# A change to a kernel

A Trainium2 kernel in raw Bass. Each change is traced through the code before it is run; then its result is given, and at the end why.

## The inputs

From the reference program:

~~~python
kernel_name = 'mk_gps_d1_gnn_r8_c30f04'
~~~

The reference program's inputs, by name, type and shape:

~~~text
x: float32 [1250, 512]
src: int32 [20000]
dst: int32 [20000]
L0_gnn_eps: float32 []
L0_gnn_W1: float32 [512, 1024]
L0_gnn_b1: float32 [1024]
L0_gnn_g1: float32 [1024]
L0_gnn_be1: float32 [1024]
L0_gnn_W2: float32 [1024, 512]
L0_gnn_b2: float32 [512]
L0_gnn_g2: float32 [512]
L0_gnn_be2: float32 [512]
L0_mix_Wq: float32 [512, 512]
L0_mix_bq: float32 [512]
L0_mix_Wk: float32 [512, 512]
L0_mix_bk: float32 [512]
L0_mix_Wv: float32 [512, 512]
L0_mix_bv: float32 [512]
L0_mix_Wp: float32 [512, 512]
L0_mix_bp: float32 [512]
L0_ffn_hash_proj: float32 [4, 512, 64]
L0_ffn_W1: float32 [64, 512, 256]
L0_ffn_W2: float32 [64, 256, 512]
~~~

## The kernel

This version passes the check below. Parts that the changes do not touch are left out, as marked.

~~~python
import concourse.bass as bass
from concourse import mybir
from contextlib import ExitStack
import math
F32 = mybir.dt.float32
I32 = mybir.dt.int32
U32 = mybir.dt.uint32
BF16 = mybir.dt.bfloat16
F16 = mybir.dt.float16
F32R = mybir.dt.float32r
ALU = mybir.AluOpType
ACT = mybir.ActivationFunctionType
AX = mybir.AxisListType
N = 1250
NT = 10
D = 512
HID = 1024
NE = 20000
ET = 157
WIN = 28
WMAX, KSLOT = 44, 960
OHG = 4
SPREAD = 15
BATCH = [(0, 1), (1, 3), (3, 6), (6, 10)]
NX, NY = 6, 4
CH = [(0, 418), (418, 416), (834, 416)]
NEXP = 64
CAP = 156
FILL = 10
def rows(i):
    return min(128, N - 128 * i)
def window(t, m):
    a, b = 128 * t, min(128 * (t + m), NE)
    sigma = math.sqrt(128 * m) * N * max(a + b, 256) / (NE * NE)
    return 2 * math.ceil((N * (b * b - a * a) / (NE * NE) + 2 + 6 * sigma) / 2)
# ... lines 36 to 48 left out
GRP = edge_groups()
NG = len(GRP)
def front_schedule():
    due = []
    def at(t, *step):
        due.append((t, len(due), step))
    begin, pair, unit, turn = 12.0, 6.0, 2.7, 1.5
    spent = 0
    at(11.2, "prep", 0)
    at(17.0, "prep", 1)
# ... lines 59 to 67 left out
    for q, (a, b) in enumerate(BATCH):
        at(8.3 + 1.7 * (b - 1) + 0.5, "sq", q)
        at(8.3 + 1.7 * (b - 1) + 0.9, "rr", q)
    for i in range(NT):
        k = begin + pair * i
        xt = k - (3.0 if i else 1.5)
        at(xt - 1.2, "xn", i)
        at(xt, "xt", i)
        at(xt + 1, "xtc", i)
        for q in range(4):
            at(k + pair * q / 8, "kmm", i, q)
            at(k + pair * (1.45 + q / 8), "gmm", i, q)
        at(k + pair / 2 + 0.3, "kadd", i)
        at(k + pair / 2 + 1.2, "kexp", i)
        at(k + pair / 2 + 2.4, "phi", i)
        at(k + pair / 2 + 3.2, "xh", i)
    done = begin + pair * (NT + 0.95)
    at(done + 0.1, "ks")
    at(done + 0.2, "gts")
    at(done + 0.9, "ksc")
# ... lines 88 to 96 left out
    for c in range(3):
        base = first + 10 * turn * c
        for i in range(NT):
            if c == 0:
                at(base + turn * i - 1.7, "xl", i)
            at(base + turn * i - 2.0, "conv", c, i)
            at(base + turn * i, "agg", c, i)
        zb = base + (3.5 if c else 2.5)
# ... lines 105 to 132 left out
GROUPS = [(0, 4), (4, 8), (8, NT)]
ARGMAX = [(0, 3), (3, 6), (6, 8), (8, NT)]
def route_order():
    order = [("lgp", i) for i in range(5)]
    for i in range(NT):
        order += [("lgp", i)] if i >= 5 else []
        order += [("lgt", i), ("lgc", i)]
        order += [("am", q) for q, (_, e) in enumerate(ARGMAX) if e == i + 1]
    for i in range(NT):
        order += [("rt", i), ("xac", i)]
    return order + [("pick",)]
def bank_plan(order):
    filled, plan = [0] * 8, {}
    def fill(key, *banks):
        for b in banks:
            filled[b] += 1
        plan[key] = [(b, filled[b]) for b in banks]
    mix, nb = 0, 0
    for step in order:
        kind = step[0]
# ... lines 153 to 172 left out
        elif kind in ("flag", "z"):
# ... lines 174 to 176 left out
        elif kind in ("m", "p"):
# ... lines 178 to 196 left out
    for step in expert_order():
# ... lines 198 to 200 left out
def expert_order():
    order = [("tr", 0)]
    for r in range(32):
        order += [("tr", r + 1)] if r + 1 < 32 else []
        order.append(("up", r))
        order += [("down", r - 1)] if r >= 2 else []
        order.append(("hid", r))
        order += [("down", 0)] if r == 0 else []
    return order + [("down", 31)]
def gnn_mix_moe(nc, x_in, edg_in, chk_in, wcol_in, low_in, w1g, w2g, wqkvp, hp_in, vec_in, brow_in, cst_in, we_in, out):
    xn_d = nc.dram_tensor("xn_rows", [N, D], F32, kind="Internal").ap()
    xx_d = nc.dram_tensor("xx_rows", [N, D], F32, kind="Internal").ap()
    y_d = nc.dram_tensor("y_rows", [2 * N, D], F32, kind="Internal").ap()
    with ExitStack() as ctx:
        def sb(name, shape, dt=F32):
            return ctx.enter_context(nc.sbuf_tensor(name, shape, dt))
        def sem(name):
            return ctx.enter_context(nc.semaphore("s_" + name))
        mm, transpose = nc.tensor.matmul, nc.tensor.transpose
        V, A, G = nc.vector, nc.scalar, nc.gpsimd
        SPLIT, END = 20240, 44204
        cuts = [0, 5000, 10000, SPLIT, 27896, 32896, 36992, END]
        with ExitStack() as names:
            ROUND = [names.enter_context(nc.sbuf_tensor(f"ROUND_{q}", [128, cuts[q + 1] - cuts[q]], F32R))
                     for q in range(len(cuts) - 1)]
        BIG1 = sb("BIG1", [128, SPLIT])
        BIG2 = sb("BIG2", [128, END - SPLIT])
        def big(first, size):
            return BIG1[:, first:first + size] if first < SPLIT else BIG2[:, first - SPLIT:first - SPLIT + size]
        def rounded(first, size):
            q = max(k for k in range(len(ROUND)) if cuts[k] <= first)
            return ROUND[q][:, first - cuts[q]:first - cuts[q] + size]
        def by(ap, k):
            return ap.rearrange("p (k n) -> p k n", k=k)
        XA = sb("XA", [128, NT, D])
        CST = sb("CST", [128, 743])
        VEC = sb("VEC", [128, 45])
        XG4 = sb("XG4", [128, D])
        KSUM = sb("KSUM", [128, D])
        KVB = sb("KVB", [128, 4, 128])
        KSB = sb("KSB", [128, 4, 128])
        KS32 = sb("KS32", [128, 4, 32])
        EDG = sb("EDG", [128, 2, ET], I32)
        LOROW = sb("LOROW", [1, NG], I32)
        FLAG = sb("FLAG", [1, 4])
        FLAGI = sb("FLAGI", [1, 4], I32)
        EST = sb("EST", [128, 4])
        DC = sb("DC", [128, 2])
        IC = sb("IC", [128, 2], I32)
        ST = sb("ST", [128, NT, 6])
        MV = sb("MV", [128, NT, 2])
        RR = sb("RR", [128, NT])
        NM = sb("NM", [128, NT])
        RP1 = sb("RP1", [128, NT])
        BST = sb("BST", [128, 2, 3, 6])
        BMV = sb("BMV", [128, 2, 8])
        NBQ = sb("NBQ", [128, 4])
        BQ1 = sb("BQ1", [128, 4])
        OPE = sb("OPE", [128, 1])
        EPS = sb("EPS", [128, 1])
        TRIB = sb("TRIB", [128, 128], BF16)
        ONEB = sb("ONEB", [128, 128], BF16)
        TIDX = sb("TIDX", [128, 32], I32)
        SCIDX = sb("SCIDX", [128, 32], I32)
        PS = ctx.enter_context(nc.psum_tensor("PS", [128, 8, 512], F32))
        IDN = CST[:, 0:128]
        TRI = CST[:, 128:256]
        IOTA = CST[:, 256:544]
        BD = CST[:, 544:672]
        VAL = CST[:, 672:682]
        AID = CST[:, 682:702]
        ONE = CST[:, 742:743]
        b1, g1, be1 = VEC[:, 0:8], VEC[:, 8:16], VEC[:, 16:24]
        b2, g2, be2, bq = VEC[:, 24:28], VEC[:, 28:32], VEC[:, 32:36], VEC[:, 36:40]
        bv = VEC[:, 41:45]
        XT0, XN0, AT0, QT0, KK0, TM0, RW0, BR0, OH0 = 0, 10000, 20240, 27896, 32896, 34944, 36992, 41088, 42112
        XT, HTL, HTH = by(big(XT0, 5000), 4), by(rounded(XT0, 5000), 4), by(rounded(XT0 + 5000, 5000), 4)
        HTHf = HTH.bitcast(F32)
        XN, XNL, XNH = by(big(XN0, 5120), NT), by(rounded(XN0, 5120), NT), by(rounded(XN0 + 5120, 5120), NT)
        XNHf, XNLf = XNH.bitcast(F32), XNL.bitcast(F32)
        AT16 = by(big(AT0, 6250).bitcast(F16), NT)
        ATR = [rounded(AT0 + 6400 + 418 * s, 418) for s in range(3)]
        QT = by(big(QT0, 5000), 4)
        QZL, QZH = by(rounded(QT0, 5000), 4), by(rounded(RW0, 5000), 4)
        QZHf = QZH.bitcast(F32)
        GTS = by(big(KK0, 2048), 4)
        TMP = by(big(TM0, 2048), 4)
        WV = by(big(TM0, 2048), 4)
        WK, WQ = by(big(RW0, 2048), 4), by(big(RW0 + 2048, 2048), 4)
        PHI = [TMP[:, 0, :], TMP[:, 2, :], big(KK0, 512), big(KK0 + 512, 512)]
        BK, BP = big(BR0, 512), KSB[:, :, :].rearrange("p r e -> p (r e)")
        KEYOH = by(big(XT0 + 5000, OHG * KSLOT // 2).bitcast(F16), OHG)
        SRCOH = big(XT0 + 7240, OHG * 256).bitcast(F16).rearrange("p (g m w) -> p g m w", g=OHG, m=4)
        KEYF, SMF, NSM = (big(XT0 + 8264 + ET * q, ET) for q in range(3))
        IOTA16 = big(XT0 + 5000 + OHG * KSLOT // 2, NT * WMAX // 2).bitcast(F16)
        DIF = by(big(XT0 + 8884, 512).bitcast(F16), 8)
        WP = by(big(OH0, 2048), 4)
        CHK, WCOL = by(big(KK0, 2 * ET).bitcast(I32), 2), big(KK0 + 3 * ET, ET)
        SELB = big(XT0 + 9868, 128)
        KBI, REL, ORD = (big(XT0 + 9396 + ET * q, ET) for q in range(3))
        FRWi = big(KK0 + 2 * ET, ET)[0:1, :].bitcast(I32)
        ZR = [XG4[:, 0:418], KVB[:, :, :].rearrange("p r e -> p (r e)")[:, 0:418], XG4[:, 0:418]]
        ML, MH = by(rounded(AT0, 2048), 4), by(rounded(AT0 + 2048, 2048), 4)
# ... lines 304 to 314 left out
        HPX = by(big(XT0 + 5000, 1028), 4)
        HP = HPX[:, :, 0:256]
        ZERO = KVB[:, :, :].rearrange("p r e -> p (r e)")
        XNF = XN
        GXW = big(TM0, 512)
        OHW = big(TM0 + 512, 256)
        IOTAW = IOTA[:, 0:250]
        TM2 = by(big(40720, 2048), 4)
        RB = big(42768, 1152)
        RT = big(XT0, 4608)
        LG = big(41232, 2560).rearrange("p (a e) -> p a e", a=4 * NT)
        WIN1, WIN2 = (big(43792 + 160 * q, 160).rearrange("p (i a b) -> p i a b", i=NT, a=4) for q in range(2))
        IOTB, REV = big(44112, 32).bitcast(BF16), big(44144, 32).bitcast(BF16)
        AHL = big(44176, 20).bitcast(BF16)
        AHI, ALO = AHL[:, 0:20], AHL[:, 20:40]
        S1 = big(18316, 1924)
        off = [0]
        def scr(n):
            off[0] += n
            return S1[:, off[0] - n:off[0]]
        IOTAQ = scr(64).bitcast(F16)
        BEFORE = scr(16).rearrange("p (a b) -> p a b", a=4)
        SAME = scr(20)
        MX, IR, RANK = scr(40), scr(40), scr(40)
        PICK = scr(80).rearrange("p (i k h) -> p i k h", i=NT, k=2)
        REST = scr(20)
        SEL = scr(10).bitcast(BF16)
        SELI, ODDI = scr(20).bitcast(I32), scr(20).bitcast(I32)
        ODD, SIGN, BASE, PAIR = scr(20), scr(20), scr(20), scr(20)
        RAW, POSf, QS = scr(20), scr(20), scr(20)
        NM2, RSTD, VHX = scr(NT), scr(32), scr(32)
        BSX = scr(12).rearrange("p (j a) -> p j a", j=2)
        MVX = scr(4).rearrange("p (j a) -> p j a", j=2)
        SHX, NWT = scr(2).bitcast(I32), scr(2)
        FIRST = scr(1)
        QP = scr(10).bitcast(F16)
        OHS = scr(320).bitcast(BF16).rearrange("p (i e) -> p i e", i=NT)
        EQB = scr(768).bitcast(BF16).rearrange("p (a e) -> p a e", e=NEXP)
        OHE = RT[:, 0:640].bitcast(BF16).rearrange("p (i k e) -> p i k e", i=NT, k=2)
        PRD = RT[:, 640:1920].rearrange("p (i k e) -> p i k e", i=NT, k=2)
        LQ = RT[:, 1920:3200].bitcast(BF16).rearrange("p (a q) -> p a q", a=20)
        RP, RPH, RPL = (RT[:, 3200 + 320 * q:3520 + 320 * q].bitcast(BF16).rearrange("p (a r) -> p a r", a=20)
                        for q in range(3))
        VIDX = RT[:, 4200:4264].rearrange("p (a r) -> p a r", a=2)
        XG = [TM2[:, 0, :], TM2[:, 1, :], TM2[:, 2, :], XG4[:, :], big(4608, D), big(5120, D)]
        HG = S1[:, 900:1412].rearrange("p (s d) -> p s d", s=2)
        HT = TM2[:, 3, :].rearrange("p (s d) -> p s d", s=2)
        XTT = [a[:, :, :].rearrange("p r e -> p (r e)") for a in (KSB, KVB)]
        YS = [RB[:, 0:512], RB[:, 512:1024], KSUM[:, :], big(4096, D)]
        YL = big(6028, 10240).rearrange("p (i a d) -> p i a d", i=NT, a=2)
        yv = y_d.rearrange("(t a) d -> t a d", a=2)
        ring = [big(q, 2048) for q in [6028, 8076, 14220, 16268, 10124, 12172, *range(20240, 38673, 2048)]]
        ring += [XA[:, 4 * q:4 * q + 4, :].rearrange("p i d -> p (i d)") for q in range(2)]
        ring += [big(0, 2048), big(2048, 2048)]
        NR = len(ring)
        NPR = NR // 2
        HALVED = [NPR, 31]
        def slot(e):
            return e if e < NR else slot(2 * ((e - NR) // 2) + (e - NR) % 2)
        order = front_schedule()
        plan = bank_plan(order)
        ro = expert_order()
        def at_of(key):
            return plan[key][0]
        full = [sem(f"full{b}") for b in range(8)]
        moved = [sem(f"moved{b}") for b in range(8)]
# ... lines 381 to 383 left out
        sd_w = {n: sem("d_w" + n) for n in "kvqp"}
        sd_we = [sem(f"d_we{q}") for q in range(NPR)]
        sd_half, sd_xx, sd_xal = sem("d_half"), sem("d_xx"), sem("d_xal")
# ... lines 387 to 391 left out
            sem(n) for n in ("pool", "key", "dif", "oh", "soa", "sod", "koh", "st", "sq", "rr", "xn", "xh", "xl", "res0",
                             "kr", "ke", "phi", "ksum", "g", "ope", "qr", "qe", "q", "atr",
                             "agg", "hth", "htl", "qz", "qzl", "kvt", "mh"))
        (s_link, s_w1h, s_w1s, s_w2s, s_nv, s_ns, s_nb, s_relu, s_h1h, s_h1s, s_xst, s_rstd, s_nm, s_sel, s_par, s_lgz, s_ohs, s_lq,
         s_tidx, s_res, s_most) = (
            sem(n) for n in ("link", "w1h", "w1s", "w2s", "nv", "ns", "nb", "relu", "h1h", "h1s", "xst", "rstd", "nm", "sel",
                             "par", "lgz", "ohs", "lq", "tidx", "res", "most"))
# ... lines 399 to 403 left out
        EX = big(20240, 2048)
# ... lines 405 to 410 left out
        IT, IS = big(26640, 1)[0:M2, :].bitcast(I32), big(26641, 1)[0:M2, :].bitcast(I32)
        DSTC, SRCC = EDG[:, 1, :], EDG[:, 0, :]
        NKEY = {"key": 1, "bad": 2, "flag": 3}
        TILES = [0] + [t + m for t, m, _ in GRP]
        SRC_ON_ACT = [g % 3 != 0 for g in range(NG)]
        def stored(sems, last, n):
            return [(sems[q % n], 16 * (q // n + 1)) for q in range(max(0, last - n + 1), last + 1)]
        def conv_free(j):
            if j % NT == NT - 1:
                b, use = plan["agg", j // NT][3]
                return full[b], use
            return s_agg, (j // NT) * (NT - 1) + j % NT + 1
        def end_of_experts(eng):
            eng.wait_ge(s_res, 1)
            b, use = at_of(("down", 31))
            eng.wait_ge(full[b], use)
            for sm, value in stored(sd_ys, 31, NY):
                eng.wait_ge(sm, value)
        def tensor(pe):
            def products(o, ah, al, bh, bl, first, last):
                mm(o, ah, bh, start=first, stop=False)
                mm(o, ah, bl, start=False, stop=False)
                return mm(o, al, bh, start=False, stop=last)
            def bank(key):
                b, use = at_of(key)
                if use > 1:
                    pe.wait_ge(moved[b], use - 1)
                return b, use
            for step in order:
                kind = step[0]
                if kind == "xt":
                    i, n = step[1], rows(step[1])
                    if i == 0:
                        pe.wait_ge(sd_cst, 16)
                    pe.wait_ge(s_xn, i + 1)
                    b, use = bank(step)
                    for k in range(4):
                        ins = transpose(PS[:, b, 128 * k:128 * k + n], XN[0:n, i, 128 * k:128 * k + 128], IDN[0:n, 0:n])
                    ins.then_inc(full[b], 1)
                elif kind == "kmm":
                    i, k = step[1:]
                    n, cs, (b, use) = rows(i), slice(128 * i, 128 * i + rows(i)), at_of(("k", i))
                    if k == 0:
                        bx, ux = at_of(("xt", i))
                        pe.wait_ge(moved[bx], ux)
                        if i == 0:
                            pe.wait_ge(sd_w["k"], 16)
                        bank(("k", i))
                    ins = mm(PS[0:n, b, :], XT[:, k, cs], WK[:, k, :], start=(k == 0), stop=(k == 3))
                    if k == 3:
                        ins.then_inc(full[b], 1)
                elif kind == "gmm":
                    i, k = step[1:]
                    n = rows(i)
                    if k == 0:
                        pe.wait_ge(s_phi, i + 1)
                    ins = mm(PS[:, 4 + k, :], XN[0:n, i, 128 * k:128 * k + 128], PHI[i % 4][0:n, :], start=(i == 0),
                             stop=(i == NT - 1))
                    if i == NT - 1:
                        b, use = plan["gts"][k]
                        ins.then_inc(full[b], 1)
                    elif k == 3:
                        ins.then_inc(s_g, 1)
                elif kind == "ks":
                    b, use = bank(step)
                    pe.wait_ge(s_ksum, NT)
                    mm(PS[:, b, :], KVB[:, 0, :], KSUM[:, :], start=True, stop=True).then_inc(full[b], 1)
                    b, use = plan[step][1]
# ... lines 479 to 494 left out
                    ins.then_inc(full[b], 1)
                elif kind == "qmm":
                    r, c, k = step[1:]
                    (o, w), (b, use) = CH[c], at_of(("q", r, c))
                    f = slice(128 * r, 128 * r + 128)
                    if k == 0:
                        if r == 0 and c == 0:
                            pe.wait_ge(sd_w["q"], 16)
                        bank(("q", r, c))
                    ins = mm(PS[:, b, 0:w], WQ[:, k, f], XT[:, k, o:o + w], start=(k == 0), stop=(k == 3))
                    if k == 3:
                        ins.then_inc(full[b], 1)
                elif kind == "z":
# ... lines 508 to 520 left out
                elif kind == "agg":
                    c, i = step[1:]
                    n, (o, w) = rows(i), CH[c]
                    j = NT * c + i
                    pe.wait_ge(s_atr, j + 1)
                    if c == 0:
                        pe.wait_ge(s_xl, i + 1)
                    for f4 in range(4):
                        b, use = plan["agg", c][f4]
                        f = slice(128 * f4, 128 * f4 + 128)
# ... lines 531 to 595 left out
            def rows_of_x(f):
                pe.wait_ge(s_res0, NT)
                for g, (a, e) in enumerate(GROUPS):
                    b, use = bank(("xat", f, g))
                    for i in range(a, e):
                        ins = transpose(PS[:, b, 128 * (i - a):128 * (i - a) + rows(i)], XA[0:rows(i), i, 128 * f:128 * f + 128],
                                        IDN[0:rows(i), 0:rows(i)])
                    ins.then_inc(full[b], 1)
# ... lines 604 to 718 left out
        def vector(dve):
            done = [0]
            def link(ins):
                done[0] += 1
                ins.then_inc(s_link, 1)
                dve.wait_ge(s_link, done[0])
# ... lines 725 to 729 left out
            for step in order:
# ... lines 731 to 821 left out
                                    ALU.add).then_inc(moved[b], 1)
                elif kind == "qphi":
                    r, c = step[1:]
                    o, w = CH[c]
                    dve.wait_ge(s_qe, 4 * c + r + 1)
                    V.tensor_tensor(QT[:, r, o:o + w], QT[:, r, o:o + w], TMP[:, 2 * (r % 2) + 1, 0:w],
                                    ALU.max).then_inc(s_q, 1)
                elif kind == "xl":
                    i, n = step[1], rows(step[1])
                    dve.wait_ge(s_xh, i + 1)
                    if i < NT - 1:
                        dve.wait_ge(s_g, i + 1)
                    else:
                        b, use = plan["gts"][3]
                        dve.wait_ge(full[b], use)
                    V.tensor_tensor(XNL[0:n, i, :], XN[0:n, i, :], XNHf[0:n, i, :], ALU.subtract).then_inc(s_xl, 1)
                elif kind == "zr":
                    c = step[1]
                    b, use = at_of(("z", c))
                    dve.wait_ge(full[b], use)
                    if c == 2:
                        for bb, ub in plan["zb", 0]:
                            dve.wait_ge(full[bb], ub)
                    V.reciprocal(ZR[c][:, 0:CH[c][1]], PS[:, b, 0:CH[c][1]]).then_inc(moved[b], 1)
                elif kind == "flagd":
                    b, use = at_of(("flag",))
# ... lines 848 to 858 left out
                elif kind == "qzl":
# ... lines 860 to 862 left out
                    V.tensor_tensor(QZL[:, r, o:o + w], QT[:, r, o:o + w], QZHf[:, r, o:o + w],
                                    ALU.subtract).then_inc(s_qzl, 1)
                elif kind == "ht":
                    f, c = step[1:]
                    (b, use), (o, w) = plan["agg", c][f], CH[c]
                    dve.wait_ge(s_ope, 3)
                    dve.wait_ge(full[b], use)
                    V.scalar_tensor_tensor(XT[:, f, o:o + w], XT[:, f, o:o + w], OPE[:, 0:1], PS[:, b, 0:w], ALU.mult,
                                           ALU.add).then_inc(moved[b], 1)
                elif kind == "htl":
# ... lines 873 to 875 left out
                    V.tensor_tensor(HTL[:, f, o:o + w], XT[:, f, o:o + w], HTHf[:, f, o:o + w],
                                    ALU.subtract).then_inc(s_htl, 1)
                elif kind == "kvd":
                    b, use = at_of(("kvt",))
# ... lines 880 to 895 left out
                elif kind == "ml":
                    r, (b, use) = step[1], at_of(("m", step[1]))
                    dve.wait_ge(s_mh, r + 1)
                    V.tensor_tensor(ML[:, r, :], PS[:, b, :], MHf[:, r, :], ALU.subtract).then_inc(moved[b], 1)
                elif kind == "pa":
                    i, n, (b, use) = step[1], rows(step[1]), at_of(("p", step[1]))
                    dve.wait_ge(full[b], use)
                    V.scalar_tensor_tensor(XA[0:n, i, :], XA[0:n, i, :], RP1[0:n, i:i + 1], PS[0:n, b, :], ALU.mult,
                                           ALU.add).then_inc(moved[b], 1)
                elif kind == "w1l":
                    t = step[1]
                    dve.wait_ge(s_w1h, t + 1)
                    V.tensor_tensor(W1L[:, t, :], W1[:, t, :], W1Hf[:, t, :], ALU.subtract).then_inc(s_w1s, 1)
            def residual(i):
                n, (b, use) = rows(i), at_of(("p", i))
                dve.wait_ge(moved[b], use)
                V.scalar_tensor_tensor(XA[0:n, i, :], XA[0:n, i, :], NM[0:n, i:i + 1], BP[0:n, :], ALU.add,
                                       ALU.add).then_inc(s_res0, 1)
# ... lines 914 to 942 left out
            def add_x(f):
                for g, (a, e) in enumerate(GROUPS):
                    o, w = 128 * a, min(128 * e, N) - 128 * a
                    b, use = at_of(("xat", f, g))
                    dve.wait_ge(full[b], use)
                    dve.wait_ge(s_relu, 9 + f if f < 3 else 12 + g)
                    V.tensor_tensor(H2[:, f, o:o + w], H2[:, f, o:o + w], PS[:, b, 0:w], ALU.add).then_inc(moved[b], 1)
# ... lines 950 to 1048 left out
            def spread(p):
                for j in range(2):
                    r = 2 * p + j
                    dve.wait_ge(sd_xg[r % NX], 16 * (r // NX + 1))
                    V.bn_stats(BSX[:, j, :], XG[r % NX]).then_inc(s_xst, 1)
                    dve.wait_ge(s_xst, r + 1)
                    ins = V.bn_aggr(MVX[:, j, :], BSX[:, j, :])
                link(ins)
                link(V.tensor_scalar(VHX[:, 2 * p:2 * p + 2], MVX[:, :, 1], 1e-5, 0.5, ALU.add, ALU.mult))
            def root(p):
                v, y = VHX[:, 2 * p:2 * p + 2], RSTD[:, 2 * p:2 * p + 2]
                link(V.tensor_scalar(SHX, v.bitcast(I32), 1, None, ALU.arith_shift_right))
                link(V.tensor_scalar(y.bitcast(I32), SHX, -1.0, float(0x5f3759df - 2 ** 22 - 2 ** 31), ALU.mult, ALU.add))
                for q in range(3):
                    link(V.tensor_tensor(NWT, y, y, ALU.mult))
                    link(V.tensor_tensor(NWT, NWT, v, ALU.mult))
                    ins = V.scalar_tensor_tensor(y, NWT, 1.5, y, ALU.subtract, ALU.mult)
                    if q < 2:
                        link(ins)
                ins.then_inc(s_rstd, 1)
# ... lines 1069 to 1103 left out
        def scalar(act):
            act.dma_start(CST[:, :], cst_in[:, 0:743]).then_inc(sd_cst, 16)
            act.dma_start(WK, wqkvp[0].rearrange("(k p) n -> p k n", p=128)).then_inc(sd_w["k"], 16)
            act.dma_start(VEC[:, :], vec_in[:, :]).then_inc(sd_vec, 16)
            act.dma_start(BK, brow_in[:, 0:512]).then_inc(sd_brow, 16)
            act.dma_start(BP, brow_in[:, 512:1024]).then_inc(sd_brow, 16)
            act.dma_start(SELB, cst_in[:, 743:871]).then_inc(sd_brow, 16)
            act.dma_start(WQ, wqkvp[2].rearrange("(k p) n -> p k n", p=128)).then_inc(sd_w["q"], 16)
            act.dma_start(WP, wqkvp[3].rearrange("(k p) n -> p k n", p=128)).then_inc(sd_w["p"], 16)
            for step in order:
                kind = step[0]
                if kind == "sq":
# ... lines 1116 to 1120 left out
                elif kind == "xn":
                    i, n = step[1], rows(step[1])
                    act.wait_ge(s_rr, 1 + sum(i >= b for _, b in BATCH[:-1]))
                    A.activation(XN[0:n, i, :], XA[0:n, i, :], ACT.Identity, bias=NM[0:n, i:i + 1],
                                 scale=RR[0:n, i:i + 1]).then_inc(s_xn, 1)
                elif kind == "xtc":
                    i, n, (b, use) = step[1], rows(step[1]), at_of(("xt", step[1]))
                    act.wait_ge(full[b], use)
                    pv = PS[:, b, :].rearrange("p (k n) -> p k n", k=4)[:, :, 0:n]
                    A.copy(XT[:, :, 128 * i:128 * i + n], pv).then_inc(moved[b], 1)
                elif kind == "xh":
                    i, n = step[1], rows(step[1])
                    act.wait_ge(s_xn, i + 1)
                    A.copy(XNH[0:n, i, :], XN[0:n, i, :]).then_inc(s_xh, 1)
                elif kind == "oh" and SRC_ON_ACT[step[1]]:
                    g, (t0, m, w) = step[1], GRP[step[1]]
# ... lines 1137 to 1161 left out
                elif kind == "gts":
                    for k in range(4):
                        b, use = plan["gts"][k]
                        act.wait_ge(full[b], use)
                        if k == 0:
                            act.wait_ge(s_ksum, NT)
                        A.copy(GTS[:, k, :], PS[:, b, :]).then_inc(moved[b], 1)
                elif kind == "qact":
                    r, c = step[1:]
                    (o, w), (b, use) = CH[c], at_of(("q", r, c))
                    e1 = TMP[:, 2 * (r % 2) + 1, 0:w]
                    m = 4 * c + r
                    if m < 2:
                        act.wait_ge(s_phi, NT)
                        act.wait_ge(s_ope, 3)
                    else:
# ... lines 1178 to 1211 left out
            def norm(t, m, buf):
                act.wait_ge(s_nv, t + 1)
                A.activation(m[:, 3:4], m[:, 2:3], ACT.Sqrt).then_inc(s_ns, 1)
                act.wait_ge(s_nb, t + 1)
                for a, e in GROUPS if t == 11 else [(0, NT)]:
                    part = buf[:, 128 * a:min(128 * e, N)]
                    A.activation(part, part, ACT.Relu, bias=m[:, 7:8], scale=m[:, 5:6]).then_inc(s_relu, 1)
# ... lines 1219 to 1281 left out
        def gpsimd(pool):
# ... lines 1283 to 1287 left out
            for step in order:
                kind = step[0]
                if kind == "phi":
                    i, n = step[1], rows(step[1])
                    u = PHI[i % 4][0:n, :]
                    pool.wait_ge(s_phi, i + 1)
                    if i == 0:
                        G.tensor_copy(KSUM[:, :], u).then_inc(s_ksum, 1)
                    else:
                        pool.wait_ge(s_ksum, i)
                        G.tensor_tensor(KSUM[0:n, :], KSUM[0:n, :], u, ALU.add).then_inc(s_ksum, 1)
                elif kind == "wide":
                    pool.wait_ge(s_key, NKEY["flag"])
                    far = pool.value_load(FLAGI[0:1, 0:1], min_val=0, max_val=2000)
                    with pool.If(far >= WIN):
                        wide_pool(pool)
            b, use = at_of(("m", 3))
            pool.wait_ge(full[b], use)
            G.memset(ZERO, 0.0).then_inc(s_pool, 1)
            G.memset(XG4[:, 128:512], 0.0)
# ... lines 1308 to 1311 left out
            def gather_pair(r):
                G.indirect_dma_start(out=XG[r % NX], out_offset=None, in_=xx_d[:, :],
                                     in_offset=bass.IndirectOffsetOnAxis(ap=TIDX[:, r:r + 1], axis=0),
                                     bounds_check=N - 1, oob_is_err=False).then_inc(sd_xg[r % NX], 16)
            def scatter_pair(r):
                b, use = at_of(("down", r))
                pool.wait_ge(moved[b], use)
                G.indirect_dma_start(out=y_d[:, :], out_offset=bass.IndirectOffsetOnAxis(ap=SCIDX[:, r:r + 1], axis=0),
                                     in_=YS[r % NY], in_offset=None, bounds_check=2 * N - 1,
                                     oob_is_err=False).then_inc(sd_ys[r % NY], 16)
            step = [0]
            def chain(ins):
                step[0] += 1
                ins.then_inc(s_par, 1)
                pool.wait_ge(s_par, step[0])
# ... lines 1327 to 1356 left out
        def sync(sp):
            def load_expert(e):
                sp.dma_start(ring[slot(e)], we_in[e]).then_inc(sd_we[e // 2 % NPR], 16)
            def load_half(e, h):
                sp.dma_start(ring[slot(e)][:, 1024 * h:1024 * h + 1024],
                             we_in[e][:, 1024 * h:1024 * h + 1024]).then_inc(sd_we[e // 2 % NPR] if h else sd_half, 16)
# ... lines 1363 to 1365 left out
            for i in range(NT):
                n = rows(i)
                sp.dma_start(XA[0:n, i, :], x_in[128 * i:128 * i + n, :]).then_inc(sd_row[i], 16)
                if i == 2:
                    sp.dma_start(LOROW[:, :], low_in[:, 0:NG]).then_inc(sd_edg, 16)
                    sp.dma_start(FRWi, low_in[:, NG:NG + ET]).then_inc(sd_edg, 16)
            sp.wait_ge(s_q, 12)
            sp.dma_start(WV, wqkvp[1].rearrange("(k p) n -> p k n", p=128)).then_inc(sd_w["v"], 16)
            sp.wait_ge(s_key, NKEY["flag"])
            for b, use in plan["agg", 2]:
                sp.wait_ge(full[b], use)
            far = sp.value_load(FLAGI[0:1, 0:1], min_val=0, max_val=2000)
# ... lines 1378 to 1432 left out
            def link(ins):
                n[0] += 1
                ins.then_inc(ra["dve"], 1)
                eng.wait_ge(ra["dve"], n[0])
# ... lines 1437 to 1463 left out
        def wide_sp(eng):
            for i in range(NT):
                m = rows(i)
                eng.wait_ge(ra["x"], i + 1)
                eng.dma_start(xn_d[128 * i:128 * i + m, :], XNF[0:m, i, :]).then_inc(ra["s"], 16)
            eng.wait_ge(ra["s"], 16 * NT)
            eng.wait_ge(ra["end"], 1)
        def wide_pool(eng):
            eng.wait_ge(ra["s"], 16 * NT)
            with eng.Fori(0, ET):
                eng.wait_ge(ra["idx"], 1)
                eng.sem_clear(ra["idx"])
                G.indirect_dma_start(out=GXW, out_offset=None, in_=xn_d[:, :],
                                     in_offset=bass.IndirectOffsetOnAxis(ap=IC[:, 0:1], axis=0)).then_inc(fu["xg"], 16)
                eng.drain().then_inc(ra["row"], 1)
# ... lines 1479 to 1500 left out
        def take(eng, name, value):
            eng.wait_ge(fu[name], value)
            eng.sem_clear(fu[name])
        def full_dve(eng):
            n = [0]
            def link(ins):
                n[0] += 1
                ins.then_inc(fu["dve"], 1)
                eng.wait_ge(fu["dve"], n[0])
# ... lines 1510 to 1553 left out
        def full_pool(eng):
            with eng.Fori(0, NEXP):
                take(eng, "idx", 1)
                G.indirect_dma_start(out=XG[0][0:M2, :], out_offset=None, in_=xx_d[:, :],
                                     in_offset=bass.IndirectOffsetOnAxis(ap=IT, axis=0)).then_inc(fu["xg"], 16)
                eng.drain().then_inc(fu["row"], 1)
                take(eng, "yc", 1)
                G.indirect_dma_start(out=y_d[:, :], out_offset=bass.IndirectOffsetOnAxis(ap=IS, axis=0),
                                     in_=YS[0][0:M2, :], in_offset=None, bounds_check=2 * N - 1,
                                     oob_is_err=False).then_inc(fu["ys"], 16)
                eng.drain().then_inc(fu["sc"], 1)
        def full_sp(eng):
            with eng.Fori(0, NEXP) as e:
                take(eng, "load", 1)
                eng.dma_start(EX[:, :], we_in[bass.ds(e, 1), :, :].rearrange("a p n -> (a p) n")).then_inc(fu["w"], 16)
            take(eng, "end", 1)
        def full_act(eng):
            with eng.Fori(0, NEXP):
                take(eng, "gelu", 1)
                A.activation(HT[:, 0, 0:2 * M2], PS[:, 2, 0:2 * M2], ACT.Gelu).then_inc(fu["hid"], 1)
# ... lines 1574 to 1619 left out
def kernel(**inputs):
# ... lines 1621 to 1625 left out
    def tiles(a):
        return a.reshape(ET, 128).T
# ... lines 1628 to 1639 left out
    def cols(a):
        return a.reshape(-1, 128).T
# ... lines 1642 to 1658 left out
    ins, args = {}, []
    for name, a in arrays.items():
        a = np.ascontiguousarray(a)
        ins[f"in_{name}"] = a
        args.append(nc.dram_tensor(f"in_{name}", a.shape, _mybir.dt.from_np(a.dtype), kind="ExternalInput").ap())
    out = nc.dram_tensor("out_0", (N, D), _mybir.dt.float32, kind="ExternalOutput").ap()
# ... lines 1665 to 1668 left out
~~~

## The check

Each version is built for the chip and then run in the instruction-level simulator with its race detector on. The run must end, and the outputs must be finite and agree with the reference within bounds. A version can fail by a data race, a semaphore race, a deadlock, NaN or inf, wrong values, a read of memory that it has not written, or a refusal by the build. The simulator fills memory that was never written with NaN and refuses most reads of bytes that still belong to an earlier tile. The race detector takes semaphore waits and drains, with what follows from them, as order. Queue order serves between TensorE's matmuls and transposes, except in the row-tile case below; on another engine it does not order a compute instruction's write after an earlier compute instruction's read, whatever the distance. It also counts as data races, when nothing orders them, two engines on one PSUM bank and 32-partition quadrant, reads included; two matmuls from different row tiles of one tiling mode into one bank and quadrant; and two Pool instructions in which different Q7 cores both read or both write the same 16 partitions, the cores being counted from each operand's start partition. A wait on an engine's compute instruction covers its earlier compute instructions. Most reads of SBUF or PSUM bytes last written under another tensor's name are refused, padding included.

## Change 1, to the kernel above

~~~diff
--- before.py
+++ after.py
@@ -24,6 +24,7 @@
 BATCH = [(0, 1), (1, 3), (3, 6), (6, 10)]
 NX, NY = 6, 4
 CH = [(0, 418), (418, 416), (834, 416)]
+QCH = [(0, 512), (512, 512), (1024, 226)]
 NEXP = 64
 CAP = 156
 FILL = 10
@@ -52,7 +53,7 @@
     due = []
     def at(t, *step):
         due.append((t, len(due), step))
-    begin, pair, unit, turn = 12.0, 6.0, 2.7, 1.5
+    begin, pair, unit, turn = 14.0, 6.0, 2.4, 1.5
     spent = 0
     at(11.2, "prep", 0)
     at(17.0, "prep", 1)
@@ -68,20 +69,27 @@
     for q, (a, b) in enumerate(BATCH):
         at(8.3 + 1.7 * (b - 1) + 0.5, "sq", q)
         at(8.3 + 1.7 * (b - 1) + 0.9, "rr", q)
+    for k in range(4):
+        at(8.85 + 0.01 * k, "wkh", k)
+        at(9 + 0.01 * k, "wkl", k)
+        at(12 + 0.01 * k, "wq", k)
     for i in range(NT):
         k = begin + pair * i
-        xt = k - (3.0 if i else 1.5)
-        at(xt - 1.2, "xn", i)
+        xt = k - (4.2 if i else 2.5)
+        at(xt - (1.2 if i < NT - 1 else 6), "xn", i)
         at(xt, "xt", i)
-        at(xt + 1, "xtc", i)
+        at(xt + 1, "xth", i)
+        at(xt + 1.7, "xtl", i)
+        at(k + 0.1, "xh", i)
+        at(k + 0.8, "xl", i)
         for q in range(4):
             at(k + pair * q / 8, "kmm", i, q)
-            at(k + pair * (1.45 + q / 8), "gmm", i, q)
+            at(k + pair * (1.7 + q / 8), "gmm", i, q)
         at(k + pair / 2 + 0.3, "kadd", i)
         at(k + pair / 2 + 1.2, "kexp", i)
         at(k + pair / 2 + 2.4, "phi", i)
-        at(k + pair / 2 + 3.2, "xh", i)
-    done = begin + pair * (NT + 0.95)
+        at(k + pair / 2 + 3.0, "ph", i)
+    done = begin + pair * (NT + 1.2)
     at(done + 0.1, "ks")
     at(done + 0.2, "gts")
     at(done + 0.9, "ksc")
@@ -97,8 +105,6 @@
     for c in range(3):
         base = first + 10 * turn * c
         for i in range(NT):
-            if c == 0:
-                at(base + turn * i - 1.7, "xl", i)
             at(base + turn * i - 2.0, "conv", c, i)
             at(base + turn * i, "agg", c, i)
         zb = base + (3.5 if c else 2.5)
@@ -219,7 +225,7 @@
         mm, transpose = nc.tensor.matmul, nc.tensor.transpose
         V, A, G = nc.vector, nc.scalar, nc.gpsimd
         SPLIT, END = 20240, 44204
-        cuts = [0, 5000, 10000, SPLIT, 27896, 32896, 36992, END]
+        cuts = [0, 5000, 10000, SPLIT, 27896, 32896, 36992, END, END + NT * D]
         with ExitStack() as names:
             ROUND = [names.enter_context(nc.sbuf_tensor(f"ROUND_{q}", [128, cuts[q + 1] - cuts[q]], F32R))
                      for q in range(len(cuts) - 1)]
@@ -275,7 +281,8 @@
         bv = VEC[:, 41:45]
         XT0, XN0, AT0, QT0, KK0, TM0, RW0, BR0, OH0 = 0, 10000, 20240, 27896, 32896, 34944, 36992, 41088, 42112
         XT, HTL, HTH = by(big(XT0, 5000), 4), by(rounded(XT0, 5000), 4), by(rounded(XT0 + 5000, 5000), 4)
-        HTHf = HTH.bitcast(F32)
+        HTHf, XTH = HTH.bitcast(F32), HTL
+        XTHf = XTH.bitcast(F32)
         XN, XNL, XNH = by(big(XN0, 5120), NT), by(rounded(XN0, 5120), NT), by(rounded(XN0 + 5120, 5120), NT)
         XNHf, XNLf = XNH.bitcast(F32), XNL.bitcast(F32)
         AT16 = by(big(AT0, 6250).bitcast(F16), NT)
@@ -288,6 +295,9 @@
         WV = by(big(TM0, 2048), 4)
         WK, WQ = by(big(RW0, 2048), 4), by(big(RW0 + 2048, 2048), 4)
         PHI = [TMP[:, 0, :], TMP[:, 2, :], big(KK0, 512), big(KK0 + 512, 512)]
+        PHIL = [rounded(q, 512) for q in (TM0, TM0 + 1024, KK0, KK0 + 512)]
+        PHIH = [rounded(QT0 + 2048 + 512 * q, 512) for q in range(4)]
+        WKL, WQL, WKH, WQH = (by(rounded(q, 2048), 4) for q in (RW0, RW0 + 2048, QT0, OH0))
         BK, BP = big(BR0, 512), KSB[:, :, :].rearrange("p r e -> p (r e)")
         KEYOH = by(big(XT0 + 5000, OHG * KSLOT // 2).bitcast(F16), OHG)
         SRCOH = big(XT0 + 7240, OHG * 256).bitcast(F16).rearrange("p (g m w) -> p g m w", g=OHG, m=4)
@@ -363,6 +373,12 @@
         YS = [RB[:, 0:512], RB[:, 512:1024], KSUM[:, :], big(4096, D)]
         YL = big(6028, 10240).rearrange("p (i a d) -> p i a d", i=NT, a=2)
         yv = y_d.rearrange("(t a) d -> t a d", a=2)
+        def low_part(i, flat):
+            if i < 8:
+                return flat[:, 512 * i:512 * i + 512].rearrange("p (k n) -> p k n", k=4)
+            return flat[:, 4096:5000].rearrange("p (k n) -> p k n", k=4)[:, :, 128 * (i - 8):128 * (i - 8) + rows(i)]
+        XLR = rounded(END, NT * D)
+        XLF = XLR.bitcast(F32)
         ring = [big(q, 2048) for q in [6028, 8076, 14220, 16268, 10124, 12172, *range(20240, 38673, 2048)]]
         ring += [XA[:, 4 * q:4 * q + 4, :].rearrange("p i d -> p (i d)") for q in range(2)]
         ring += [big(0, 2048), big(2048, 2048)]
@@ -392,6 +408,7 @@
             sem(n) for n in ("pool", "key", "dif", "oh", "soa", "sod", "koh", "st", "sq", "rr", "xn", "xh", "xl", "res0",
                              "kr", "ke", "phi", "ksum", "g", "ope", "qr", "qe", "q", "atr",
                              "agg", "hth", "htl", "qz", "qzl", "kvt", "mh"))
+        s_xth, s_xtr, s_wh, s_wl, s_ph, s_pl = (sem(n) for n in ("xth", "xtr", "wh", "wl", "ph", "pl"))
         (s_link, s_w1h, s_w1s, s_w2s, s_nv, s_ns, s_nb, s_relu, s_h1h, s_h1s, s_xst, s_rstd, s_nm, s_sel, s_par, s_lgz, s_ohs, s_lq,
          s_tidx, s_res, s_most) = (
             sem(n) for n in ("link", "w1h", "w1s", "w2s", "nv", "ns", "nb", "relu", "h1h", "h1s", "xst", "rstd", "nm", "sel",
@@ -453,19 +470,22 @@
                     if k == 0:
                         bx, ux = at_of(("xt", i))
                         pe.wait_ge(moved[bx], ux)
-                        if i == 0:
-                            pe.wait_ge(sd_w["k"], 16)
                         bank(("k", i))
-                    ins = mm(PS[0:n, b, :], XT[:, k, cs], WK[:, k, :], start=(k == 0), stop=(k == 3))
+                    if i == 0:
+                        pe.wait_ge(s_wl, k + 1)
+                    ins = products(PS[0:n, b, :], XTH[:, k, cs], low_part(i, XLR)[:, k, :], WKH[:, k, :], WKL[:, k, :],
+                                   k == 0, k == 3)
                     if k == 3:
                         ins.then_inc(full[b], 1)
                 elif kind == "gmm":
                     i, k = step[1:]
                     n = rows(i)
                     if k == 0:
-                        pe.wait_ge(s_phi, i + 1)
-                    ins = mm(PS[:, 4 + k, :], XN[0:n, i, 128 * k:128 * k + 128], PHI[i % 4][0:n, :], start=(i == 0),
-                             stop=(i == NT - 1))
+                        pe.wait_ge(s_pl, i + 1)
+                        pe.wait_ge(s_xl, i + 1)
+                    f = slice(128 * k, 128 * k + 128)
+                    ins = products(PS[:, 4 + k, :], XNH[0:n, i, f], XNL[0:n, i, f], PHIH[i % 4][0:n, :], PHIL[i % 4][0:n, :],
+                                   i == 0, i == NT - 1)
                     if i == NT - 1:
                         b, use = plan["gts"][k]
                         ins.then_inc(full[b], 1)
@@ -495,13 +515,17 @@
                     ins.then_inc(full[b], 1)
                 elif kind == "qmm":
                     r, c, k = step[1:]
-                    (o, w), (b, use) = CH[c], at_of(("q", r, c))
+                    (o, w), (b, use) = QCH[c], at_of(("q", r, c))
                     f = slice(128 * r, 128 * r + 128)
                     if k == 0:
                         if r == 0 and c == 0:
-                            pe.wait_ge(sd_w["q"], 16)
+                            pe.wait_ge(s_wl, 8)
                         bank(("q", r, c))
-                    ins = mm(PS[:, b, 0:w], WQ[:, k, f], XT[:, k, o:o + w], start=(k == 0), stop=(k == 3))
+                    if c < 2:
+                        xl = XLR[:, 0:4096].rearrange("p (i k n) -> p i k n", i=8, k=4)[:, 4 * c:4 * c + 4, k, :]
+                    else:
+                        xl = XLR[:, 4096 + w * k:4096 + w * k + w]
+                    ins = products(PS[:, b, 0:w], WQH[:, k, f], WQL[:, k, f], XTH[:, k, o:o + w], xl, k == 0, k == 3)
                     if k == 3:
                         ins.then_inc(full[b], 1)
                 elif kind == "z":
@@ -523,8 +547,6 @@
                     n, (o, w) = rows(i), CH[c]
                     j = NT * c + i
                     pe.wait_ge(s_atr, j + 1)
-                    if c == 0:
-                        pe.wait_ge(s_xl, i + 1)
                     for f4 in range(4):
                         b, use = plan["agg", c][f4]
                         f = slice(128 * f4, 128 * f4 + 128)
@@ -822,19 +844,17 @@
                                     ALU.add).then_inc(moved[b], 1)
                 elif kind == "qphi":
                     r, c = step[1:]
-                    o, w = CH[c]
+                    o, w = QCH[c]
                     dve.wait_ge(s_qe, 4 * c + r + 1)
                     V.tensor_tensor(QT[:, r, o:o + w], QT[:, r, o:o + w], TMP[:, 2 * (r % 2) + 1, 0:w],
                                     ALU.max).then_inc(s_q, 1)
-                elif kind == "xl":
-                    i, n = step[1], rows(step[1])
-                    dve.wait_ge(s_xh, i + 1)
-                    if i < NT - 1:
-                        dve.wait_ge(s_g, i + 1)
-                    else:
-                        b, use = plan["gts"][3]
-                        dve.wait_ge(full[b], use)
-                    V.tensor_tensor(XNL[0:n, i, :], XN[0:n, i, :], XNHf[0:n, i, :], ALU.subtract).then_inc(s_xl, 1)
+                elif kind == "xtl":
+                    i, n, (b, use) = step[1], rows(step[1]), at_of(("xt", step[1]))
+                    dve.wait_ge(s_xth, i + 1)
+                    if i == 8:
+                        dve.wait_ge(s_xn, NT)
+                    pv = PS[:, b, :].rearrange("p (k n) -> p k n", k=4)[:, :, 0:n]
+                    V.tensor_tensor(low_part(i, XLR), pv, XTHf[:, :, 128 * i:128 * i + n], ALU.subtract).then_inc(moved[b], 1)
                 elif kind == "zr":
                     c = step[1]
                     b, use = at_of(("z", c))
@@ -866,6 +886,7 @@
                     f, c = step[1:]
                     (b, use), (o, w) = plan["agg", c][f], CH[c]
                     dve.wait_ge(s_ope, 3)
+                    dve.wait_ge(s_xtr, 9)
                     dve.wait_ge(full[b], use)
                     V.scalar_tensor_tensor(XT[:, f, o:o + w], XT[:, f, o:o + w], OPE[:, 0:1], PS[:, b, 0:w], ALU.mult,
                                            ALU.add).then_inc(moved[b], 1)
@@ -899,6 +920,8 @@
                     V.tensor_tensor(ML[:, r, :], PS[:, b, :], MHf[:, r, :], ALU.subtract).then_inc(moved[b], 1)
                 elif kind == "pa":
                     i, n, (b, use) = step[1], rows(step[1]), at_of(("p", step[1]))
+                    if i == 0:
+                        dve.wait_ge(sd_xal, 32)
                     dve.wait_ge(full[b], use)
                     V.scalar_tensor_tensor(XA[0:n, i, :], XA[0:n, i, :], RP1[0:n, i:i + 1], PS[0:n, b, :], ALU.mult,
                                            ALU.add).then_inc(moved[b], 1)
@@ -1109,7 +1132,6 @@
             act.dma_start(BP, brow_in[:, 512:1024]).then_inc(sd_brow, 16)
             act.dma_start(SELB, cst_in[:, 743:871]).then_inc(sd_brow, 16)
             act.dma_start(WQ, wqkvp[2].rearrange("(k p) n -> p k n", p=128)).then_inc(sd_w["q"], 16)
-            act.dma_start(WP, wqkvp[3].rearrange("(k p) n -> p k n", p=128)).then_inc(sd_w["p"], 16)
             for step in order:
                 kind = step[0]
                 if kind == "sq":
@@ -1123,11 +1145,18 @@
                     act.wait_ge(s_rr, 1 + sum(i >= b for _, b in BATCH[:-1]))
                     A.activation(XN[0:n, i, :], XA[0:n, i, :], ACT.Identity, bias=NM[0:n, i:i + 1],
                                  scale=RR[0:n, i:i + 1]).then_inc(s_xn, 1)
-                elif kind == "xtc":
+                elif kind == "xth":
                     i, n, (b, use) = step[1], rows(step[1]), at_of(("xt", step[1]))
                     act.wait_ge(full[b], use)
                     pv = PS[:, b, :].rearrange("p (k n) -> p k n", k=4)[:, :, 0:n]
-                    A.copy(XT[:, :, 128 * i:128 * i + n], pv).then_inc(moved[b], 1)
+                    A.copy(XTH[:, :, 128 * i:128 * i + n], pv).then_inc(s_xth, 1)
+                elif kind == "wkh":
+                    act.wait_ge(sd_w["k"], 16)
+                    A.copy(WKH[:, step[1], :], WK[:, step[1], :]).then_inc(s_wh, 1)
+                elif kind == "ph":
+                    i, n = step[1], rows(step[1])
+                    act.wait_ge(s_phi, i + 1)
+                    A.copy(PHIH[i % 4][0:n, :], PHI[i % 4][0:n, :]).then_inc(s_ph, 1)
                 elif kind == "xh":
                     i, n = step[1], rows(step[1])
                     act.wait_ge(s_xn, i + 1)
@@ -1168,7 +1197,7 @@
                         A.copy(GTS[:, k, :], PS[:, b, :]).then_inc(moved[b], 1)
                 elif kind == "qact":
                     r, c = step[1:]
-                    (o, w), (b, use) = CH[c], at_of(("q", r, c))
+                    (o, w), (b, use) = QCH[c], at_of(("q", r, c))
                     e1 = TMP[:, 2 * (r % 2) + 1, 0:w]
                     m = 4 * c + r
                     if m < 2:
@@ -1296,6 +1325,34 @@
                     else:
                         pool.wait_ge(s_ksum, i)
                         G.tensor_tensor(KSUM[0:n, :], KSUM[0:n, :], u, ALU.add).then_inc(s_ksum, 1)
+                    pool.wait_ge(s_ksum, i + 1)
+                    pool.wait_ge(s_ph, i + 1)
+                    G.tensor_tensor(PHIL[i % 4][0:n, :], u, PHIH[i % 4].bitcast(F32)[0:n, :], ALU.subtract).then_inc(s_pl, 1)
+                elif kind == "wkl":
+                    k = step[1]
+                    pool.wait_ge(s_wh, k + 1)
+                    G.tensor_tensor(WKL[:, k, :], WK[:, k, :], WKH.bitcast(F32)[:, k, :], ALU.subtract).then_inc(s_wl, 1)
+                elif kind == "wq":
+                    k = step[1]
+                    if k == 0:
+                        pool.wait_ge(sd_w["q"], 16)
+                        pool.wait_ge(s_wh, 4)
+                    G.tensor_copy(WQH[:, k, :], WQ[:, k, :]).then_inc(s_wh, 1)
+                    pool.wait_ge(s_wh, 5 + k)
+                    G.tensor_tensor(WQL[:, k, :], WQ[:, k, :], WQH.bitcast(F32)[:, k, :], ALU.subtract).then_inc(s_wl, 1)
+                elif kind == "xl":
+                    i, n, (b, use) = step[1], rows(step[1]), at_of(("xt", step[1]))
+                    pool.wait_ge(s_xh, i + 1)
+                    pool.wait_ge(full[b], use)
+                    G.tensor_tensor(XNL[0:n, i, :], XN[0:n, i, :], XNHf[0:n, i, :], ALU.subtract).then_inc(s_xl, 1)
+                elif kind == "ks":
+                    b, use = at_of(("q", 3, 2))
+                    pool.wait_ge(full[b], use)
+                    for i in range(9):
+                        n = 128 if i < 8 else 226
+                        xs = slice(128 * i, 128 * i + n)
+                        lo = low_part(i, XLF) if i < 8 else by(XLF[:, 4096:5000], 4)
+                        G.tensor_tensor(XT[:, :, xs], XTHf[:, :, xs], lo, ALU.add).then_inc(s_xtr, 1)
                 elif kind == "wide":
                     pool.wait_ge(s_key, NKEY["flag"])
                     far = pool.value_load(FLAGI[0:1, 0:1], min_val=0, max_val=2000)
@@ -1371,6 +1428,10 @@
                     sp.dma_start(FRWi, low_in[:, NG:NG + ET]).then_inc(sd_edg, 16)
             sp.wait_ge(s_q, 12)
             sp.dma_start(WV, wqkvp[1].rearrange("(k p) n -> p k n", p=128)).then_inc(sd_w["v"], 16)
+            sp.dma_start(WP, wqkvp[3].rearrange("(k p) n -> p k n", p=128)).then_inc(sd_w["p"], 16)
+            sp.wait_ge(s_xtr, 9)
+            sp.dma_start(XA[:, 0:9, :], x_in[0:1152, :].rearrange("(i p) d -> p i d", p=128)).then_inc(sd_xal, 16)
+            sp.dma_start(XA[0:N - 1152, 9, :], x_in[1152:N, :]).then_inc(sd_xal, 16)
             sp.wait_ge(s_key, NKEY["flag"])
             for b, use in plan["agg", 2]:
                 sp.wait_ge(full[b], use)
~~~

### Trace

1. The diff in order.
 - QCH = (0,512), (512,512), (1024,226) is added; begin and unit change.
 - Schedule: wkh, wkl, wq, xth, xtl, ph are added; xn 9 moves earlier; xh and xl move into the K phase; gmm moves later.
 - cuts gains ROUND_7, 5120 columns from END.
 - Views: XTH, PHIL, PHIH, WKL, WQL, WKH, WQH, XLR. Semaphores: xth, xtr, wh, wl, ph, pl.
 - PE: kmm, gmm and qmm become three-product sums; agg loses its s_xl wait.
 - DVE: xtl replaces xl; ht waits s_xtr 9; pa 0 waits sd_xal 32.
 - ACT: xth, wkh, ph; the early WP load goes.
 - Pool: PHIL, wkl, wq, xl and, at "ks", the rebuild of XT.
 - SP: WP load and XA reload after s_q 12.

2. Where is ROUND_7? ROUND_0..6 sum to 44204 columns, as BIG1 + BIG2 do, and `XA` is the next allocation, 10*512 = 5120 columns. ROUND_6 holds 7212*4 = 28848 bytes and BIG2 95856; both are 16 over a multiple of 32, so padding would shift both chains alike. XLR is therefore exactly XA, and no space is added.

3. Does xtl overwrite XA rows still needed? Trip 0 writes columns 0:512, XA row 0. DVE waits `s_xth, 1`; ACT's xth waited full of xt 0; PE's transpose waited `s_xn` 1, so ACT has read XA row 0, and s_rr puts the statistics before that. Trip 4 is the same on row 4. Trip 8 writes inside 4096:5000 with rows of 226, spanning XA rows 8 and 9; `if i == 8: dve.wait_ge(s_xn, NT)` covers row 9. Trip 9 writes offsets 128:226 of each 226 run. No early overwrite.

4. Can that s_xn 10 wait deadlock? For i = 9, k = 68 and xt = 63.8, so xn 9 is at 57.8; xn 8 is at 56.6 and xth 8 at 58.8. ACT issues xn 9 before xth 8, and xn 9 needs only the statistics. No cycle.

5. PSUM bank of xt: ACT reads in xth, increments s_xth, then DVE reads and increments `moved[b]`. The two reads never overlap, and kmm waits moved. `tensor_tensor` has one PSUM input, which the Trainium skill permits; its second input is SBUF.

6. Weights. ACT copies WK to WKH at QT0 after sd_w k. Pool's wkl k waits s_wh k+1 and writes WKL over WK. wq 0 waits s_wh 4 before Pool starts incrementing s_wh, so ACT's and Pool's increments are separated; each wq waits 5+k. kmm 0 waits s_wl 1..4 and qmm 8. WQH is 42112..44160, below END = 44204, and clear of BK (41088..41600). WP formerly loaded there early; now it loads after s_q 12, which follows all twelve q banks and so every read of WQH. pmm's DMA semaphore sd_w p still receives one 16.

7. PHI. phi i: Pool adds KSUM, waits s_ksum i+1 and s_ph i+1, then writes PHIL over PHI. That is after ACT's read of u and Pool's own read. gmm waits s_pl i+1. PHI slot reuse at i+4: does DVE wait for gmm i? That wait sits in lines left out; the old code needed it for the same bytes, and s_g still comes with the last product of k == 3. ACT's PHIH write for i+4 waits s_phi i+5, so it inherits that order.

8. XN. Pool's xl waits s_xh i+1 (ACT has read XN) and full of xt i (PE has read XN), then writes XNL in place. The old waits on s_g went with the old readers: gmm now reads XNH and XNL after `pe.wait_ge(s_xl, i + 1)`. PE passes s_xl 10 in gmm 9 before any agg, so the deleted agg wait is covered.

9. Accumulation. gmm uses start only at i == 0 on the first product, in four separate banks 4..7; kmm and qmm start at k == 0 on their first product. No second start falls inside a group.

10. qmm widths: 512 is one bank, and TMP's 512 columns hold it. xl for c < 2 is [4,128] per partition against a flat 512 output; element counts agree, and 4c:4c+4 at c = 1 gives tiles 4..7. c = 2 reads 4096+226k, matching low_part. Whether the builder minds the extra dimension is not shown. Consumers in CH: 418 ≤ 512, 834 ≤ 1024, 1250 = 1250, so a count of four per chunk still covers what each reader needs.

11. QT over WKH and PHIH: qact 0 writes QT columns over WKH; the wait s_phi 10 follows the last kmm. Chunk r = 2 writes 2500.., over PHIH. gmm 9 ends near 80.45, before done = 81.2; ACT's gts at done + 0.2 waits all four G banks. The q steps' times are in lines left out, but ACT's wait on a q bank covers earlier PE work.

12. Rebuild. Pool waits full of q(3,2), the last q group, so reads of XTH and XLR are over. Nine trips: 128 columns for 0..7, then 226 at 1024, ending at 1250. XT = high + low is written under BIG1's name, the name ht reads; ht waits s_xtr 9. Pool steps after this are only "wide", so blocking here starves no producer of q.

13. XA reload: SP waits s_xtr 9, so XLF has been read. Two DMAs of 16 meet `sd_xal, 32`, rows 0..1151 and 98 more; pa 0 waits, and later pa and residual follow on DVE. Rewriting under XA's name satisfies the name check. Is sd_xal used elsewhere? It was declared before and no printed line waits on it; a later reader could lie in sync's left-out lines. That cannot be settled here.

14. Weighing. No printed line shows a fault. The riskiest new access is xtl's write of XLR over XA, closed by the s_xn chain and its i == 8 wait, and on the return side by `sp.wait_ge(s_xtr, 9)` with `dve.wait_ge(sd_xal, 32)`. The leftover doubts are the unseen uses of sd_xal and the 3-D moving operand. A pass is the forecast.

Verdict before the run: it passes the check (chance of passing: 69 in 100).

### Result

The version passed the check.

## Why change 1 passed

A near version read memory that it had not written, or went out of bounds:

~~~text
RuntimeError: Attempt to read data for sbuf tensor XA (id: 16) accessed memory that's potentially conflicting with
  - ROUND_7 (line 230, 
~~~

From that version to this one:

~~~diff
--- before.py
+++ after.py
@@ -378,5 +378,6 @@
                 return flat[:, 512 * i:512 * i + 512].rearrange("p (k n) -> p k n", k=4)
             return flat[:, 4096:5000].rearrange("p (k n) -> p k n", k=4)[:, :, 128 * (i - 8):128 * (i - 8) + rows(i)]
-        XLR, XLF = rounded(END, NT * D), XA[:, :, :].rearrange("p i d -> p (i d)")
+        XLR = rounded(END, NT * D)
+        XLF = XLR.bitcast(F32)
         ring = [big(q, 2048) for q in [6028, 8076, 14220, 16268, 10124, 12172, *range(20240, 38673, 2048)]]
         ring += [XA[:, 4 * q:4 * q + 4, :].rearrange("p i d -> p (i d)") for q in range(2)]
~~~

The risk is one block of bytes with two names. `XLR = rounded(END, NT * D)` is ROUND_7, 5120 columns laid over XA. In "xtl", `V.tensor_tensor(low_part(i, XLR), ...)` writes the low parts there as ROUND_7. Later the Pool's "ks" step reads them to rebuild XT. The check refuses most reads of bytes last written under another tensor's name.

Here `XLF = XLR.bitcast(F32)` keeps that read under ROUND_7. The near version had `XLF = XA[:, :, :].rearrange(...)`: the same bytes under the name XA. Its message says a read of "sbuf tensor XA" conflicts with ROUND_7. The reader is likely the "ks" add, since XLF is the only thing that differs between the versions.

Going back to XA is safe because the bytes are rewritten first. SP waits `sp.wait_ge(s_xtr, 9)`, after all nine rebuild trips, and reloads XA with two DMAs. `dve.wait_ge(sd_xal, 32)` holds "pa" 0 until both have landed.

Going the other way, no XA row is overwritten before ACT's "xn" has read it. `s_xth` stands behind the transpose and its "xn", and for the last 904 columns, which span rows 8 and 9, `if i == 8: dve.wait_ge(s_xn, NT)` covers row 9.

On a chip. No chip run of this version is shown, and a pass in the simulator leaves that open.

The trace in hindsight. The forecast was right. Steps 3, 12 and 13 carry the outcome, with step 2 placing ROUND_7 exactly over XA.

There is one gap. Step 12 closes the rebuild by order and names BIG1 for the result, and step 13 applies the name check to the XA reload. No step says under which name XLF is read, the one point where the near version failed.

The result settles, for the build and simulator, the open doubts in steps 10 and 13: the [4,128] moving operand is accepted, and unseen uses of sd_xal do no harm. It also bears out step 7's PHI slot reuse and step 11's unseen q times, which rested on left-out lines.

To carry over. When a change lays a second tensor name over bytes already in use, check for every read which name wrote those bytes last, including views used only for reading, as well as the waits for taking the bytes over and handing them back.
